# Two layers: recurrence with top-two experts, then attention with top-eight experts

A Trainium2 kernel in raw Bass, and a series of changes to it. Each change is traced through the code, then its result is given.

The kernel runs on five engine queues in raw form, ordered only by semaphores. In the first layer PE, ACT and DVE step a recurrence and work expert units in between, while Pool scatters token rows into `xs0_dram` and gathers results from `ys0_dram`. In the second layer attention runs in two halves, and between them a loop of `NBODY` = 42 bodies turns slot tiles, applies `gate1` and `down1` columns chosen by bytes of `pair_row`, masks the hidden values with `own`, and stores to `ys_dram`. Pool then gathers eight rows per token into the 16 slots of `rows_g`, and DVE adds them up during the second attention half. Much scratch is shared: `small`, `own` and the gather slots are all views of `rows_g`.

## The inputs

The reference program's inputs, by name, type and shape:

~~~text
L0_attn_x: float32 [16, 256, 128]
L0_attn_A: float32 [64, 64]
L0_attn_Bw: float32 [64, 128]
L0_attn_Bb: float32 [64]
L0_attn_Cw: float32 [128, 64]
L0_attn_Cb: float32 [128]
L0_attn_Dw: float32 [128, 128]
L0_attn_Db: float32 [128]
L0_attn_W_ih: float32 [384, 128]
L0_attn_b_ih: float32 [384]
L0_attn_W_hh: float32 [384, 128]
L0_attn_b_hh: float32 [384]
L0_attn_proj_w: float32 [128, 128]
L0_attn_proj_b: float32 [128]
L0_attn_gate_w: float32 [2, 128]
L0_attn_gate_b: float32 [2]
L0_ffn_Wr: float32 [128, 8]
L0_ffn_W1: float32 [8, 128, 512]
L0_ffn_b1: float32 [8, 512]
L0_ffn_W2: float32 [8, 512, 128]
L0_ffn_b2: float32 [8, 128]
L1_attn_wq: float32 [1024, 128]
L1_attn_bq: float32 [1024]
L1_attn_wk: float32 [1024, 128]
L1_attn_bk: float32 [1024]
L1_attn_wv: float32 [1024, 128]
L1_attn_bv: float32 [1024]
L1_attn_wo: float32 [128, 1024]
L1_attn_bo: float32 [128]
L1_ffn_router_w: float32 [160, 128]
L1_ffn_expert_bias: float32 [160]
L1_ffn_w_gate: float32 [160, 64, 128]
L1_ffn_w_down: float32 [160, 128, 64]
L1_ffn_w_gate_shared: float32 [64, 128]
L1_ffn_w_down_shared: float32 [128, 64]
~~~

## The kernel

This version passes the check below. Parts that the changes do not touch are left out, as marked.

~~~python
from contextlib import ExitStack
import numpy as np
import concourse.bass as bass
from concourse import mybir
ALU = mybir.AluOpType
ACT = mybir.ActivationFunctionType
F32 = mybir.dt.float32
BF16 = mybir.dt.bfloat16
I32 = mybir.dt.int32
F32R = mybir.dt.float32r
U8 = mybir.dt.uint8
AX_X = mybir.AxisListType.X
P = 128
B, T = 16, 256
NTOK = B * T
NT = NTOK // P
NG = NTOK // 512
E0, F0 = 8, 512
FC = F0 // P
CAP0 = int(NTOK * 1.25 / E0)
SLOTS0 = 2 * CAP0 * E0
UNITS0 = 2 * CAP0 // 256
STEPS_MOE = UNITS0 * E0 * 4
STEPS_BEFORE = 40
STEPS_RESIDENT = 0
EPS = 1e-5
HEADS, HD = 16, 64
PAIRS = HEADS // 2
E1, TOPK1, F1 = 160, 8, 64
SLOT_TILES = -(-(NTOK * TOPK1 // P + E1 // 2) // 8) * 8
SLOTS = SLOT_TILES * P
NBODY = SLOT_TILES // 8
HB = B // 2
class Count:
    def __init__(self, sem):
        self.sem, self.n = sem, 0
    def raised_by(self, ins):
        self.n += 1
        ins.then_inc(self.sem, 1)
        return self.n
def build(nc, x, gin_w, half_w, misc_w, cols, rows, b2, w1, b1, w2,
          attn_w, attn_cols, attn_rows, router, router_row, w_gate, w_down, shared_gate, shared_down,
          jcols, sel_w, iotas, out):
    with ExitStack() as ctx:
        def sb(name, shape, dt=F32):
            return ctx.enter_context(nc.sbuf_tensor(name, shape, dt))
        def bank(name):
            return ctx.enter_context(nc.psum_tensor(name, [P, 512], F32))
        def sem(name):
            return ctx.enter_context(nc.semaphore(name))
# ... lines 51 to 66 left out
        def sb(name, shape, dt=F32, stack=layer0):
            return stack.enter_context(nc.sbuf_tensor(name, shape, dt))
# ... lines 69 to 83 left out
        slots0_xT = sb("slots0_xT", [P, 256])
        slots0_y = sb("slots0_y", [P, 2, P])
        second = sb("second", [P, NT, P])
        slot_to = sb("slot_to", [P, NT, 2], I32)
# ... lines 88 to 102 left out
        def sb(name, shape, dt=F32):
            return ctx.enter_context(nc.sbuf_tensor(name, shape, dt))
        def under(name, before, shape, dt):
            with ExitStack() as stack:
                if before:
                    stack.enter_context(nc.sbuf_tensor(name + "_before", [P, before], F32))
                return stack.enter_context(nc.sbuf_tensor(name, shape, dt))
# ... lines 110 to 112 left out
        down1 = down_stack.enter_context(nc.sbuf_tensor("down1", [P, E1 // 2, P], F32))
# ... lines 114 to 128 left out
        sd_w = sb("sd_w", [F1, P])
        place8 = sb("place8", [P, NT, TOPK1])
        slot = sb("slot", [P, NT, TOPK1], I32)
        w8 = sb("w8", [P, NT, TOPK1])
        top8 = sb("top8", [P, NT, TOPK1])
        pair_row = sb("pair_row", [1, 4 * P], U8)
        edge = sb("edge", [P, SLOT_TILES])
# ... lines 136 to 141 left out
        rows_g = sb("rows_g", [P, 16, P])
        small = rows_g[:, :, :].rearrange("p n d -> p (n d)")
        rT = small[:, 0:E1]
        cnt_f, cnt_inc, cnt_even, first_odd = (small[:, E1 + E1 // 2 * k:E1 + E1 // 2 * (k + 1)] for k in range(4))
        sel_f = small[:, E1:E1 + 63]
        cnt_i = small[:, 3 * E1:3 * E1 + E1 // 2].bitcast(I32)
        rrow, offs = small[0:1, 4 * E1:5 * E1], small[:, 5 * E1:6 * E1]
        junk = small[:, 6 * E1:8 * E1].rearrange("p (k e) -> p k e", e=E1)
        par_row = small[:, 8 * E1:8 * E1 + 4 * P]
        bias_b = par_row[0:65, 0:E1 // 2].bitcast(BF16)
        bf = small[:, 8 * E1 + 4 * P:].bitcast(BF16)
        upper_b, ones_b, sel_b, tile_tot = bf[:, 0:P], bf[:, P:2 * P], bf[:, 2 * P:2 * P + 63], bf[0:NT, 320:320 + E1]
        attn_stack = ExitStack()
        def sb(name, shape, dt=F32, stack=attn_stack):
            return stack.enter_context(nc.sbuf_tensor(name, shape, dt))
# ... lines 157 to 165 left out
        rsums = sb("rsums", [P, 2, 2])
        ctx_sb = sb("ctx_sb", [P, 2, P])
        ctxT = sb("ctxT", [P, 2 * P])
        attn_stack.close()
        def sb(name, shape, dt=F32):
            return ctx.enter_context(nc.sbuf_tensor(name, shape, dt))
        slots_x = sb("slots_x", [P, 2, 512])
        slots_xT = sb("slots_xT", [P, 2, 512])
        hid = sb("hid", [P, 2, 512])
        hidT = sb("hidT", [P, 2, 512])
        own = rows_g[:, 8:16, :].rearrange("p (h s) d -> p h (s d)", h=2)
        slots_y = sb("slots_y", [P, 2, 512])
        ps_rec = [bank("ps_rec0"), bank("ps_rec1")]
        ps_up = [bank("ps_up0"), bank("ps_up1")]
        ps_y = ctx.enter_context(nc.psum_tensor("ps_y", [P, 2, 512], F32))
        ps_t = [bank("ps_t0"), bank("ps_t1")]
        ps_r, ps_n, ps_zv, ps_rows = ps_rec[0], ps_rec[1], ps_t[0], ps_t[1]
        ps_qk, ps_v, ps_s, ps_ctx, ps_o = ps_rec[0], ps_rec[1], ps_up, ps_t[0], ps_t[1]
        x_loaded = [sem(f"x_loaded{c}") for c in range(4)]
        consts_loaded = sem("consts_loaded")
        w1_loaded = [sem("w1_loaded0"), sem("w1_loaded1")]
        w2_loaded = [sem("w2_loaded0"), sem("w2_loaded1")]
        dve_done = sem("dve_done")
        centred = sem("centred")
        squared = sem("squared")
        var_ready = sem("var_ready")
        std_ready = sem("std_ready")
        xn_ready = sem("xn_ready")
        turned = sem("turned")
        xnT_ready = sem("xnT_ready")
        gin_mm = sem("gin_mm")
        gin_act = sem("gin_act")
        gin_dve = sem("gin_dve")
        biases_ready = sem("biases_ready")
        bias_rows = sem("bias_rows")
        zeros_ready = sem("zeros_ready")
        logits_ready = sem("logits_ready")
        shifted = sem("shifted")
        exps_ready = sem("exps_ready")
        onehot_ready = sem("onehot_ready")
        ranks_ready = sem("ranks_ready")
        slots0_ready = sem("slots0_ready")
        zeroed0 = sem("zeroed0")
        first_scaled = sem("first_scaled")
        scattered0 = [sem("scattered0_even"), sem("scattered0_odd")]
        gathered0 = [sem("rows0_gathered_even"), sem("rows0_gathered_odd")]
        rnn_ready = sem("rnn_ready")
        ssm_ready = sem("ssm_ready")
        r_done = sem("r_done")
        n_done = sem("n_done")
        zv_done = sem("zv_done")
        thr_ready = sem("thr_ready")
        thzv_ready = sem("thzv_ready")
        sumn_ready = sem("sumn_ready")
        cand_ready = sem("cand_ready")
        x0_in = sem("x0_in")
        x0_turned = sem("x0_turned")
        x0T_ready = sem("x0T_ready")
        y0_out = sem("y0_out")
        y0_stored = sem("y0_stored")
        up_ready = sem("up_ready")
        gelu_ready = sem("gelu_ready")
        down_done = sem("down_done")
        dve_step = sem("dve_step")
        silu_th = sem("silu_th")
        acc_final = sem("acc_final")
        y_ready = sem("y_ready")
        y_scaled = sem("y_scaled")
        y_used = sem("y_used")
        x1_ready = sem("x1_ready")
        stored = sem("stored")
        table_ready = sem("table_ready")
        attn_loaded = sem("attn_loaded")
# ... lines 239 to 284 left out
        y1_done = sem("y1_done")
        gathered = [sem(f"gathered{i}") for i in range(16)]
        x_in, x_turned, xT_ready, up1_done, silu1_done, h_turned, hT_ready, down1_done, y_out, y_stored = (
            [sem(f"{name}{h}") for h in range(2)] for name in
# ... lines 289 to 291 left out
        xs_dram = nc.dram_tensor("xs_dram", (SLOTS, P), F32, kind="Internal").ap()
        ys_dram = nc.dram_tensor("ys_dram", (SLOTS, P), F32, kind="Internal").ap()
        xs0_dram = nc.dram_tensor("xs0_dram", (SLOTS0 + 2 * NTOK, P), F32, kind="Internal").ap()
        ys0_dram = nc.dram_tensor("ys0_dram", (SLOTS0 + P, P), F32, kind="Internal").ap()
        pair_dram = nc.dram_tensor("pair_dram", (4 * P,), U8, kind="Internal").ap()
        par_dram = nc.dram_tensor("par_dram", (4 * P,), F32, kind="Internal").ap()
        block = ctx.enter_context(nc.Block())
        @block.sync
        def _(sp):
# ... lines 301 to 304 left out
            with sp.Fori(0, SLOTS0 // 1024) as i:
                sp.dma_start(xs0_dram[bass.ds(i * 1024, 1024), :].rearrange("(p r) d -> p (r d)", p=P), zeros[:, :]) \
                    .then_inc(zeroed0, 16)
            sp.dma_start(ys0_dram[SLOTS0:, :], zeros[:, 0:P]).then_inc(zeroed0, 16)
            with sp.Fori(0, SLOTS // 1024) as i:
                sp.dma_start(xs_dram[bass.ds(i * 1024, 1024), :].rearrange("(p r) d -> p (r d)", p=P), zeros[:, :]) \
                    .then_inc(zeroed, 16)
            def load_unit(g):
                sp.dma_start(slots0_x[:, :, :], xs0_dram[bass.ds(g * 256, 256), :].rearrange("(s p) d -> p s d", p=P)) \
                    .then_inc(x0_in, 16)
            for k in range(2):
# ... lines 316 to 318 left out
            with sp.Fori(0, UNITS0 * E0) as g:
                sp.wait_ge(x0_turned, g + 1)
                load_unit((g + 1) % (UNITS0 * E0))
                sp.wait_ge(y0_out, g + 2)
                sp.dma_start(ys0_dram[bass.ds(g * 256, 256), :].rearrange("(s p) d -> p s d", p=P),
                             slots0_y[:, :, :]).then_inc(y0_stored, 16)
            sp.wait_ge(x1_ready, NG)
            sp.wait_ge(x0_in, 16 * (UNITS0 * E0 + 1))
# ... lines 327 to 341 left out
            def load_slots(it, h):
                sp.dma_start(slots_x[:, h, :].rearrange("p (s d) -> p s d", d=P),
                             xs_dram[bass.ds(it * 1024 + h * 512, 512), :].rearrange("(s p) d -> p s d", p=P)) \
                    .then_inc(x_in[h], 16)
            for k in range(2):
                sp.wait_ge(scattered[k], 16 * NT * TOPK1 // 2)
            sp.wait_ge(o_evicted, HB)
            for h in range(2):
                load_slots(0, h)
                sp.wait_ge(x_turned[h], 1)
                load_slots(1, h)
                sp.sem_inc(y_stored[h], 16)
            with sp.Fori(0, NBODY) as it:
                for h in range(2):
                    sp.wait_ge(x_turned[h], it + 2)
                    load_slots((it + 2) % NBODY, h)
                for h in range(2):
                    sp.wait_ge(y_out[h], it + 2)
                    sp.dma_start(ys_dram[bass.ds(it * 1024 + h * 512, 512), :].rearrange("(s p) d -> p s d", p=P),
                                 slots_y[:, h, :].rearrange("p (s d) -> p s d", d=P)).then_inc(y_stored[h], 16)
            outd = out.rearrange("(n p) d -> p n d", p=P)
            for g in range(NG):
                sp.wait_ge(y1_done, g + 1)
                sp.dma_start(outd[:, 4 * g:4 * g + 4, :], x_tok[:, 4 * g:4 * g + 4, :]).then_inc(stored, 16)
            sp.wait_ge(stored, 16 * NG)
            sp.wait_ge(zeroed, 16 * (SLOTS // 1024))
            for h in range(2):
                sp.wait_ge(x_in[h], 16 * (NBODY + 2))
                sp.wait_ge(y_stored[h], 16 * (NBODY + 1))
        @block.gpsimd
        def _(pool):
            nc.gpsimd.memset(zeros[:, :], 0.0).then_inc(zeros_ready, 1)
            def load_expert(e):
                pool.dma_start(w1_sb[:, e % 2, :], w1[e]).then_inc(w1_loaded[e % 2], 16)
                pool.dma_start(w2_sb[:, e % 2, :, :], w2[e].rearrange("(c p) d -> p c d", p=P)) \
                    .then_inc(w2_loaded[e % 2], 16)
            load_expert(0)
            load_expert(1)
            pool.wait_ge(slots0_ready, 1)
            pool.wait_ge(zeroed0, 16 * (SLOTS0 // 1024 + 1))
            pool.wait_ge(rnn_ready, STEPS_RESIDENT + 1)
            for n in range(NT):
                for k in range(2):
                    if n:
                        pool.wait_ge(scattered0[k], 16 * n)
                    nc.gpsimd.indirect_dma_start(xs0_dram, bass.IndirectOffsetOnAxis(ap=slot_to[:, n, k:k + 1], axis=0),
                                                 xn_tok[:, n, :], None).then_inc(scattered0[k], 16)
            for e in range(2, E0):
                pool.wait_ge(down_done, 4 * UNITS0 * (e - 1))
                load_expert(e)
            for k in range(2):
                pool.wait_ge(scattered0[k], 16 * NT)
            pool.wait_ge(y0_stored, 16 * (UNITS0 * E0 + 1))
            pool.wait_ge(rnn_ready, STEPS_BEFORE + STEPS_MOE + STEPS_RESIDENT + 1)
            for n in range(NT):
                for k, dst in enumerate((xn_tok, second)):
                    if n:
                        pool.wait_ge(gathered0[k], 16 * n)
                    nc.gpsimd.indirect_dma_start(dst[:, n, :], None, ys0_dram,
                                                 bass.IndirectOffsetOnAxis(ap=slot_from[:, n, k:k + 1], axis=0)) \
                        .then_inc(gathered0[k], 16)
            pool.wait_ge(slots_ready, 1)
            pool.wait_ge(zeroed, 16 * (SLOTS // 1024))
            for n in range(NT):
                for k in range(TOPK1):
                    if n or k >= 2:
                        pool.wait_ge(scattered[k % 2], 16 * (n * (TOPK1 // 2) + k // 2))
                    nc.gpsimd.indirect_dma_start(xs_dram, bass.IndirectOffsetOnAxis(ap=slot[:, n, k:k + 1], axis=0),
                                                 xn_tok[:, n, :], None).then_inc(scattered[k % 2], 16)
            for h in range(2):
                pool.wait_ge(y_stored[h], 16 * (NBODY + 1))
            for i in range(NT * TOPK1):
                if i >= 16:
                    pool.wait_ge(acc1_used, i - 15)
                if i >= 2:
                    pool.wait_ge(gathered[(i - 2) % 16], 16 * ((i - 2) // 16 + 1))
                nc.gpsimd.indirect_dma_start(rows_g[:, i % 16, :], None, ys_dram,
                                             bass.IndirectOffsetOnAxis(
                                                 ap=slot[:, i // TOPK1, i % TOPK1:i % TOPK1 + 1], axis=0)) \
                    .then_inc(gathered[i % 16], 16)
        @block.scalar
        def _(act):
            act.dma_start(misc[:, :], misc_w).then_inc(consts_loaded, 16)
            act.dma_start(ginw[:, :], gin_w).then_inc(consts_loaded, 16)
            act.dma_start(halfw[:, :], half_w).then_inc(consts_loaded, 16)
            act.dma_start(cols_sb[:, :], cols).then_inc(consts_loaded, 16)
            act.dma_start(rows_sb[:, :], rows).then_inc(consts_loaded, 16)
            act.dma_start(b2_sb[:, :], b2.partition_broadcast(P)).then_inc(consts_loaded, 16)
            act.dma_start(b1_sb[:, :], b1).then_inc(consts_loaded, 16)
            def layer_norm(layer, scratch):
                for c in range(4):
                    act.wait_ge(centred, 4 * layer + c + 1)
                    nc.scalar.activation(scratch[:, 1024 * c:1024 * c + 1024],
                                         xn_tok[:, 8 * c:8 * c + 8, :].rearrange("p n d -> p (n d)"),
                                         ACT.Square).then_inc(squared, 1)
                act.wait_ge(var_ready, layer + 1)
                nc.scalar.activation(ln_std[:, :], ln_sq[:, :], ACT.Sqrt, bias=eps_col[:, :], scale=1.0 / P) \
                    .then_inc(std_ready, 1)
            layer_norm(0, scr2)
            for g in range(NG):
                act.wait_ge(turned, g + 1)
                nc.scalar.copy(xnT[:, 512 * g:512 * g + 512], ps_t[g % 2][:, :]).then_inc(xnT_ready, 1)
                if g == 0:
                    act.wait_ge(biases_ready, 1)
                for k in range(2):
                    act.wait_ge(gin_mm, 4 * g + k + 1)
                    nc.scalar.activation(gin[:, k, 2 * g:2 * g + 2, :],
                                         ps_up[k][:, :].rearrange("p (b t) -> p b t", b=2),
                                         ACT.Identity, bias=gin_bias[:, k:k + 1]).then_inc(gin_act, 1)
            act.wait_ge(shifted, 1)
            nc.scalar.activation(scr[:, 0:256], scr[:, 0:256], ACT.Exp).then_inc(exps_ready, 1)
            nc.scalar.activation(gate[:, :, :], gate[:, :, :], ACT.Tanh, scale=0.5).then_inc(exps_ready, 1)
            def step(t):
                act.wait_ge(r_done, t + 1)
                nc.scalar.activation(th_r[:, :], ps_r[:, 0:16], ACT.Tanh, scale=0.5).then_inc(thr_ready, 1)
                act.wait_ge(zv_done, t + 1)
                nc.scalar.activation(th_zv[:, :, :].rearrange("p k b -> p (k b)"), ps_zv[:, 0:32], ACT.Tanh,
                                     scale=0.5).then_inc(thzv_ready, 1)
                act.wait_ge(sumn_ready, t + 1)
                nc.scalar.activation(cand[:, :], sumn[:, :], ACT.Tanh, scale=0.5).then_inc(cand_ready, 1)
            def rows_out(g):
                act.wait_ge(x0_turned, g + 1)
                nc.scalar.copy(slots0_xT[:, :], ps_rows[:, 0:256]).then_inc(x0T_ready, 1)
            def unit(e, g):
                for j, chunks in enumerate(((0,), (1, 2), (3,), ())):
                    step(STEPS_BEFORE + g * 4 + j)
                    for c in chunks:
                        act.wait_ge(up_ready, g * 4 + c + 1)
                        if c >= 2:
                            act.wait_ge(down_done, g * 4 + c - 1)
                        nc.scalar.activation(h_sb[:, c % 2, :], ps_up[c % 2][:, 0:256], ACT.Gelu,
                                             bias=b1_sb[:, bass.ds(e * 4 + c, 1)]).then_inc(gelu_ready, 1)
                rows_out(g + 1)
            act.wait_ge(consts_loaded, 16 * 7)
# ... lines 476 to 505 left out
            def copy_inputs(b, x):
                nc.scalar.activation(xb[:, :], xnT[:, bass.ds((b % B) * T, T)], ACT.Identity).then_inc(xb_ready, 1)
            def inputs_high(b, x):
                nc.scalar.activation(xr[:, 0, :], xnT[:, bass.ds((b % B) * T, T)], ACT.Identity).then_inc(xr_high, 1)
            def qk_out(p, j, x, waits):
                act.wait_ge(q_mm, p + 1 + x)
                if waits:
                    act.wait_ge(scores_done, p * 2 - 2)
                nc.scalar.activation(qT[:, j % 2, 0, :], ps_qk[:, 0:T], ACT.Identity, bias=acols[:, 0, j:j + 1])
                nc.scalar.activation(kT[:, j % 2, 0, :], ps_qk[:, T:2 * T], ACT.Identity, bias=acols[:, 1, j:j + 1]) \
                    .then_inc(qk_high, 1)
            def probs_out(h, waits):
                act.wait_ge(tr_done, h + 1)
                if waits:
                    act.wait_ge(pv_done, h - 1)
                nc.scalar.copy(probsT[:, 1, :, :].rearrange("p c t -> p (c t)"), ps_y[:, 1, :]) \
                    .then_inc(pt_copied[1], 1)
            def ctx_out(p, waits):
                act.wait_ge(ctxt_done, p + 1)
                if waits:
                    act.wait_ge(out_done, p)
                nc.scalar.copy(ctxT[:, :], ps_v[:, T:2 * T]).then_inc(ctxT_ready, 1)
# ... lines 528 to 571 left out
            def xT_out(it, h):
                act.wait_ge(x_turned[h], it + 1)
                nc.scalar.copy(slots_xT[:, h, :], ps_rec[h][:, :]).then_inc(xT_ready[h], 1)
            def silu(it, h):
                act.wait_ge(up1_done[h], it + 1)
                act.wait_ge(h_turned[h], it + 1)
                nc.scalar.activation(hid[:, h, :], ps_up[h][:, :], ACT.Silu).then_inc(silu1_done[h], 1)
# ... lines 579 to 599 left out
        def _(pe):
            pe.wait_ge(consts_loaded, 16 * 7)
            def turn(g, layer=0):
                pe.wait_ge(xn_ready, 4 * layer + g // 2 + 1)
                if g >= 2:
                    pe.wait_ge(xnT_ready, NG * layer + g - 1)
                for s in range(4):
                    last = nc.tensor.transpose(ps_t[g % 2][:, 128 * s:128 * s + 128], xn_tok[:, 4 * g + s, :], ident)
                last.then_inc(turned, 1)
# ... lines 609 to 629 left out
            def keep_warm(n):
                for _ in range(n):
                    nc.tensor.matmul(ps_y[:, 1, :], warm_b[:, 0:P], warm_b[:, 0:512], start=True, stop=True)
            def input_r(t):
                nc.tensor.matmul(ps_r[:, 0:16], ident, gin[:, 0, :, t], start=True, stop=False, skip_group_check=True)
            def input_zv(t):
                nc.tensor.matmul(ps_zv[:, 0:32], ident, gin[:, 1:3, :, t], start=True, stop=False,
                                 skip_group_check=True)
# ... lines 638 to 658 left out
            def turn_rows(g):
                pe.wait_ge(x0_in, 16 * (g + 1))
                if not isinstance(g, int):
                    pe.wait_ge(x0T_ready, g)
                for s in range(2):
                    last = nc.tensor.transpose(ps_rows[:, P * s:P * s + P], slots0_x[:, s, :], ident)
                last.then_inc(x0_turned, 1)
            def up(g, ep, wbuf, j):
                if j == 0:
                    pe.wait_ge(x0T_ready, g + 1)
                    pe.wait_ge(w1_loaded[wbuf], 16 * (ep + 1))
                if j >= 2:
                    pe.wait_ge(gelu_ready, g * 4 + j - 1)
                nc.tensor.matmul(ps_up[j % 2][:, 0:256], w1_sb[:, wbuf, P * j:P * j + P], slots0_xT[:, :],
                                 start=True, stop=True).then_inc(up_ready, 1)
            def down(g, ep, wbuf, j):
                pe.wait_ge(gelu_ready, g * 4 + j + 1)
                if j == 0:
                    pe.wait_ge(w2_loaded[wbuf], 16 * (ep + 1))
                    pe.wait_ge(y0_out, g + 1)
                for s in range(2):
                    last = nc.tensor.matmul(ps_y[:, 0, P * s:P * s + P], h_sb[:, j % 2, P * s:P * s + P],
                                            w2_sb[:, wbuf, j, :], start=(j == 0 and s == 0), stop=(j == 3),
                                            skip_group_check=True)
                last.then_inc(down_done, 1)
            def unit(g, ep, wbuf):
                def last_early():
                    down(g, ep, wbuf, 2)
                    turn_rows(g + 1)
                t = STEPS_BEFORE + g * 4
                step(t, lambda: up(g, ep, wbuf, 0), lambda: up(g, ep, wbuf, 1))
                step(t + 1, lambda: up(g, ep, wbuf, 2), lambda: down(g, ep, wbuf, 0))
                step(t + 2, lambda: up(g, ep, wbuf, 3), lambda: down(g, ep, wbuf, 1))
                step(t + 3, last_early, lambda: down(g, ep, wbuf, 3))
# ... lines 693 to 757 left out
            def three_passes(dst, left, right):
                for k, (a_, b_) in enumerate(((0, 0), (0, 1), (1, 0))):
                    last = nc.tensor.matmul(dst, left[a_], right[b_], start=(k == 0), stop=(k == 2))
                return last
# ... lines 762 to 793 left out
            def turn_probs(h, p, a, waits):
                pe.wait_ge(exp_done, h * 2 + 2)
                if waits:
                    pe.wait_ge(pt_copied[a], p)
                for kc in range(2):
                    for i in range(2):
                        last = nc.tensor.transpose(ps_y[:, a, T * kc + P * i:T * kc + P * i + P],
                                                   probs[:, a, i, P * kc:P * kc + P], ident)
                last.then_inc(tr_done, 1)
# ... lines 803 to 814 left out
            def turn_ctx(p, last_v):
                pe.wait_ge(normed, p + 1)
                pe.wait_ge(v_ready, last_v)
                for i in range(2):
                    last = nc.tensor.transpose(ps_v[:, T + P * i:T + P * i + P], ctx_sb[:, i, :], ident)
                last.then_inc(ctxt_done, 1)
            def project(p, j, b_out):
                pe.wait_ge(ctxT_ready, p + 1)
                if j == 0 and b_out is not None:
                    pe.wait_ge(o_evicted, b_out)
                for i in range(2):
                    last = nc.tensor.matmul(ps_o[:, P * i:P * i + P], ctxT[:, P * i:P * i + P],
                                            aw[:, 3, P * j:P * j + P], start=(j == 0 and i == 0), stop=(j == PAIRS - 1),
                                            skip_group_check=True)
                last.then_inc(out_done, 1)
# ... lines 830 to 851 left out
                                project(p - 2, jo, None if first else b)
            def attend_half(b0, x):
                pe.wait_ge(w_split, x + 1)
                qk_mm(b0, 0, b0 * PAIRS, x)
                v_mm_(b0, 0, b0 * PAIRS, x, False)
                attend(b0, x, True)
                with pe.Fori(b0 + 1, b0 + HB) as b:
                    attend(b, x, False)
                p = (b0 + HB) * PAIRS
                turn_probs(2 * p - 1, p - 1, 1, True)
                values(2 * p - 2, p - 1, PAIRS - 1, 0, x, True)
                values(2 * p - 1, p - 1, PAIRS - 1, 1, x, True)
                for q in (p - 2, p - 1):
                    turn_ctx(q, p + 1 + x)
                    project(q, q % PAIRS, None)
            attend_half(0, 0)
            pe.wait_ge(experts_loaded, 32)
            pe.wait_ge(table_loaded, 32)
            pe.wait_ge(o_evicted, HB)
            pe.wait_ge(v_ready, HB * PAIRS + 1)
            pe.wait_ge(qk_ready, HB * PAIRS + 1)
            for h in range(2):
                pe.sem_inc(h_turned[h], 1)
            words = pair_row[:, :].bitcast(I32)
            def turn_slots(it, h):
                pe.wait_ge(x_in[h], 16 * (it + 1))
                if not isinstance(it, int):
                    pe.wait_ge(xT_ready[h], it)
                for s in range(4):
                    last = nc.tensor.transpose(ps_rec[h][:, P * s:P * s + P], slots_x[:, h, P * s:P * s + P], ident)
                last.then_inc(x_turned[h], 1)
            def turn_hidden(it, h):
                pe.wait_ge(silu1_done[h], it + 2)
                for s in range(4):
                    last = nc.tensor.transpose(ps_y[:, h, P * s:P * s + P], hid[:, h, P * s:P * s + P], ident)
                last.then_inc(h_turned[h], 1)
            for h in range(2):
                turn_slots(0, h)
            with pe.Fori(0, NBODY) as it:
                pairs = []
                for h in range(2):
                    word = pe.value_load(words[0:1, bass.ds(it * 2 + h, 1)], min_val=0, max_val=2 ** 31 - 1)
                    pairs.append([nc.s_assert_within((word // 256 ** s) % 128, 0, E1 // 2 - 1,
                                                     skip_runtime_bounds_check_because="the table holds pairs")
                                  for s in range(4)])
                    pe.wait_ge(xT_ready[h], it + 1)
                    pe.wait_ge(silu1_done[h], it + 1)
                    for s in range(4):
                        last = nc.tensor.matmul(ps_up[h][:, P * s:P * s + P], slots_xT[:, h, P * s:P * s + P],
                                                gate1[:, bass.ds(pairs[h][s] * P, P)], start=True, stop=True)
                    last.then_inc(up1_done[h], 1)
                turn_hidden(it, 0)
                turn_slots(it + 1, 0)
                turn_hidden(it, 1)
                turn_slots(it + 1, 1)
                for h in range(2):
                    pe.wait_ge(hT_ready[h], it + 1)
                    pe.wait_ge(y_out[h], it + 1)
                    for s in range(4):
                        last = nc.tensor.matmul(ps_t[h][:, P * s:P * s + P], hidT[:, h, P * s:P * s + P],
                                                down1[:, :, :].rearrange("p k n -> p (k n)")[
                                                    :, bass.ds(pairs[h][s] * P, P)], start=True, stop=True)
                    last.then_inc(down1_done[h], 1)
            for g in range(NG):
                if g >= 2:
                    pe.wait_ge(shared_ready, g - 1)
                nc.tensor.matmul(ps_y[0:F1, g % 2, :], sg_w[:, :], xnT[:, 512 * g:512 * g + 512],
                                 start=True, stop=True).then_inc(shared_mm, 1)
            pe.wait_ge(shared_ready, NG)
            for h in range(2):
                pe.wait_ge(y_stored[h], 16 * (NBODY + 1))
                pe.wait_ge(xT_ready[h], NBODY + 1)
                pe.wait_ge(y_out[h], NBODY + 1)
                pe.wait_ge(x_in[h], 16 * (NBODY + 2))
            attend_half(HB, 1)
            pe.wait_ge(o_evicted, B)
            for g in range(NG):
                if g >= 2:
                    pe.wait_ge(y1_ready, g - 1)
                for s in range(4):
                    n = 4 * g + s
                    last = nc.tensor.matmul(ps_y[:, g % 2, P * s:P * s + P], hsT[0:F1, P * n:P * n + P], sd_w[:, :],
                                            start=True, stop=True)
                last.then_inc(shared_y, 1)
        @block.vector
        def _(dve):
            steps = Count(dve_done)
            def chain(ins):
                dve.wait_ge(dve_done, steps.raised_by(ins))
            def across(col, shape):
                return col.unsqueeze(len(shape) - 1).to_broadcast(shape)
            V = nc.vector
# ... lines 944 to 981 left out
            def s3(a, k):
                return scr[:, a:a + NT * k].rearrange("p (n e) -> p n e", e=k)
# ... lines 984 to 1062 left out
            def unit(e, g):
                for j in range(4):
                    step(STEPS_BEFORE + g * 4 + j)
                dve.wait_ge(down_done, g * 4 + 4)
                dve.wait_ge(y0_stored, 16 * (g + 1))
                V.tensor_tensor(slots0_y[:, :, :], ps_y[:, 0, 0:256].rearrange("p (s d) -> p s d", d=P),
                                b2_sb[:, bass.ds(e * P, P)].unsqueeze(1).to_broadcast([P, 2, P]), ALU.add) \
                    .then_inc(y0_out, 1)
            with dve.Fori(0, STEPS_BEFORE // 4) as u:
# ... lines 1072 to 1125 left out
            def mark(n):
                dve.wait_ge(top_found, n + 1)
                V.match_replace(out=place[:, n, :], in_to_replace=top8[:, n, :], in_values=comb[:, n, :],
                                imm_value=-1.0).then_inc(marked, 1)
# ... lines 1130 to 1155 left out
            def placed(n):
                dve.wait_ge(place_read, n + 1)
                V.tensor_tensor(place[:, n, :], place[:, n, :], chosen[:, n, :], ALU.mult).then_inc(place_ready, 1)
            def places_of(n):
                dve.wait_ge(place_ready, n + 1)
                return V.max(place8[:, n, :], place[:, n, :])
# ... lines 1162 to 1192 left out
            def weights_of(n, k):
                if not (isinstance(n, int) and n == 0 and k < 2):
                    dve.wait_ge(weights_done, n * TOPK1 + k - 1)
                V.scalar_tensor_tensor(out=junk[:, k % 2, :], in0=place[:, n, :], scalar=place8[:, n, k:k + 1],
                                       in1=comb[:, n, :], op0=ALU.is_equal, op1=ALU.mult,
                                       accum_out=w8[:, n, k:k + 1]).then_inc(weights_done, 1)
            def add_row(m, t4, k):
                n = m * 4 + t4
                dve.wait_ge(gathered[(t4 % 2) * 8 + k], 16 * (m * 2 + t4 // 2 + 1))
                row = rows_g[:, (t4 % 2) * 8 + k, :]
                if k == 0:
# ... lines 1204 to 1208 left out
            def inputs_low(b, x):
                dve.wait_ge(xr_high, b + 1 + x)
                V.tensor_tensor(xr[:, 1, :], xnT[:, bass.ds((b % B) * T, T)], xr[:, 0, :].bitcast(F32), ALU.subtract) \
                    .then_inc(xr_ready, 1)
            def qk_low(p, j, x):
                dve.wait_ge(qk_high, p + 1 + x)
                for k, dst in enumerate((qT, kT)):
                    last = V.scalar_tensor_tensor(out=dst[:, j % 2, 1, :], in0=ps_qk[:, T * k:T * k + T],
                                                  scalar=acols[:, k, j:j + 1], in1=dst[:, j % 2, 0, :].bitcast(F32),
                                                  op0=ALU.add, op1=ALU.subtract)
                last.then_inc(qk_ready, 1)
            def values_out(p, j, x, waits):
                dve.wait_ge(v_mm, p + 1 + x)
                if waits:
                    dve.wait_ge(pv_done, p * 2 - 2)
                V.tensor_tensor(v_sb[:, j % 2, :, :], ps_v[:, 0:2 * P].rearrange("p (i d) -> p i d", i=2),
                                arows[:, P * j:P * j + P].unsqueeze(1).to_broadcast([P, 2, P]), ALU.add) \
                    .then_inc(v_ready, 1)
            def probs_out(h, waits):
                dve.wait_ge(tr_done, h + 1)
                if waits:
                    dve.wait_ge(pv_done, h - 1)
                V.tensor_copy(probsT[:, 0, :, :].rearrange("p c t -> p (c t)"), ps_y[:, 0, :]).then_inc(pt_copied[0], 1)
# ... lines 1232 to 1241 left out
            def output_out(b):
                dve.wait_ge(out_done, b * PAIRS + PAIRS)
                V.tensor_tensor(att[:, bass.ds(b * 2, 2), :], ps_o[:, 0:2 * P].rearrange("p (i d) -> p i d", i=2),
                                arows[:, HEADS * HD:].unsqueeze(1).to_broadcast([P, 2, P]), ALU.add) \
                    .then_inc(o_evicted, 1)
# ... lines 1247 to 1249 left out
                    for a in range(2):
                        dve.wait_ge(scores_done, p * 2 + a + 1)
                        V.tensor_reduce(negmax[:, a, :], ps_s[a][:, :].rearrange("p (i t) -> p i t", i=2), AX_X,
                                        ALU.max, negate=True).then_inc(max_ready, 1)
                    for k in range(4):
                        if x == 0:
                            weights_of(b * 4 + j // 2, j % 2 * 4 + k)
                        else:
                            add_row(b - HB, j // 2, j % 2 * 4 + k)
                    probs_out(p * 2, not (first and j == 0))
                    qk_low(p + 1, (j + 1) % PAIRS, x)
                    if j == PAIRS - 2:
                        inputs_low(b + 1, x)
                    values_out(p + 1, (j + 1) % PAIRS, x, not (first and j == 0))
                    if j == 1 and not first:
                        output_out(b - 1)
                    if not (first and j == 0):
                        normalise(p - 1, (j - 1) % PAIRS, not (first and j == 1))
            def attend_half(b0, x):
                inputs_low(b0, x)
                qk_low(b0 * PAIRS, 0, x)
                values_out(b0 * PAIRS, 0, x, False)
                attend(b0, x, True)
                with dve.Fori(b0 + 1, b0 + HB) as b:
                    attend(b, x, False)
                p = (b0 + HB) * PAIRS
                normalise(p - 1, (p - 1) % PAIRS, True)
                output_out(b0 + HB - 1)
            attend_half(0, 0)
            dve.wait_ge(weights_done, NT * TOPK1)
            chain(V.tensor_tensor(w8[:, :, :], w8[:, :, :], across(ln_mean[:, :], [P, NT, TOPK1]), ALU.mult))
            chain(V.tensor_scalar(w8[:, :, :], w8[:, :, :], 2.5, None, ALU.mult))
            dve.wait_ge(table_loaded, 32)
            chain(V.tensor_copy(edge[0:F1, :], par_row[0:F1, 0:SLOT_TILES]))
            chain(V.tensor_scalar(edge[F1:P, :], par_row[F1:P, 0:SLOT_TILES], -1.0, 0.5, ALU.mult, ALU.add))
            dve.sem_inc(y_out[1], 1)
            with dve.Fori(0, NBODY) as it:
                for h in range(2):
                    V.tensor_tensor(own[:, h, :].rearrange("p (s n) -> p s n", n=P),
                                    slot_iota.unsqueeze(1).to_broadcast([P, 4, P]),
                                    edge[:, bass.ds(it * 8 + h * 4, 4)].unsqueeze(2).to_broadcast([P, 4, P]),
                                    ALU.is_lt).then_inc(own_ready, 1)
                for h in range(2):
                    dve.wait_ge(h_turned[h], it + 2)
                    dve.wait_ge(own_ready, it * 2 + h + 1)
                    V.tensor_tensor(hidT[:, h, :], ps_y[:, h, :], own[:, h, :], ALU.mult).then_inc(hT_ready[h], 1)
                dve.wait_ge(down1_done[1], it + 1)
                dve.wait_ge(y_stored[1], 16 * (it + 1))
                V.tensor_copy(slots_y[:, 1, :], ps_t[1][:, :]).then_inc(y_out[1], 1)
            V.tensor_copy(w_qk_high[1], w_qk_high[0]).then_inc(w_split, 1)
            dve.wait_ge(w_split, 2)
            attend_half(HB, 1)
            for g in range(NG):
                q = slice(4 * g, 4 * g + 4)
                dve.wait_ge(shared_y, g + 1)
                dve.wait_ge(acc1_used, 32 * g + 32)
                V.tensor_tensor(xn_tok[:, q, :], xn_tok[:, q, :],
                                ps_y[:, g % 2, :].rearrange("p (n d) -> p n d", d=P), ALU.add).then_inc(y1_ready, 1)
            for g in range(NG):
                q = slice(4 * g, 4 * g + 4)
                dve.wait_ge(y1_silu, g + 1)
                chain(V.tensor_tensor(xn_tok[:, q, :], xn_tok[:, q, :], att[:, q, :], ALU.mult))
                V.tensor_tensor(x_tok[:, q, :], x_tok[:, q, :], xn_tok[:, q, :], ALU.add).then_inc(y1_done, 1)
def kernel(**inputs):
    import concourse.bacc as _bacc
    from concourse.bass_utils import run_bass_kernel_spmd as _run
    I = {k: np.asarray(v) for k, v in inputs.items()}
    f = np.float32
    def padT(w):
        m = np.zeros((P, P), w.dtype)
        m[:w.shape[1], :w.shape[0]] = w.T
        return m
    wih, whh = I["L0_attn_W_ih"], I["L0_attn_W_hh"]
# ... lines 1323 to 1327 left out
    desc = np.tile(np.arange(8, 0, -1, dtype=f)[None], (P, 1))
    slot_base = np.tile(np.array([e * 2 * CAP0 + k * CAP0 - 1 for k in range(2) for e in range(E0)], f)[None], (P, 1))
# ... lines 1330 to 1338 left out
    arrays = {
# ... lines 1340 to 1350 left out
        "jcols": np.arange(4 * P, dtype=f).reshape(P, 4), "sel_w": np.tile(np.eye(63, dtype=f)[31], (P, 1)),
        "iotas": np.concatenate([np.arange(P, dtype=f)[None] * np.where(np.arange(P) < F1, 1, -1).astype(f)[:, None],
                                 np.tile(np.arange(E1 // 2, dtype=f)[None], (P, 1))], 1),
# ... lines 1354 to 1356 left out
    aps = {k: nc.dram_tensor(k, v.shape, mybir.dt.from_np(v.dtype), kind="ExternalInput").ap()
           for k, v in arrays.items()}
    out = nc.dram_tensor("out", (NTOK, P), F32, kind="ExternalOutput").ap()
# ... lines 1360 to 1363 left out
~~~

## The check

Each version is built for the chip and then run in the instruction-level simulator with its race detector on. The run must end, and the outputs must be finite and agree with the reference within bounds. A version can fail by a data race (a PSUM bank conflict among them), a semaphore race, a deadlock, NaN or inf, wrong values, a read of memory that it has not written, or a refusal by the build. The simulator fills memory that was never written with NaN and refuses most reads of bytes that still belong to an earlier tile.

## Change 1, to the kernel above

~~~diff
--- before.py
+++ after.py
@@ -413,8 +413,8 @@
             for i in range(NT * TOPK1):
                 if i >= 16:
                     pool.wait_ge(acc1_used, i - 15)
-                if i >= 2:
-                    pool.wait_ge(gathered[(i - 2) % 16], 16 * ((i - 2) // 16 + 1))
+                if i >= 3:
+                    pool.wait_ge(gathered[(i - 3) % 16], 16 * ((i - 3) // 16 + 1))
                 nc.gpsimd.indirect_dma_start(rows_g[:, i % 16, :], None, ys_dram,
                                              bass.IndirectOffsetOnAxis(
                                                  ap=slot[:, i // TOPK1, i % TOPK1:i % TOPK1 + 1], axis=0)) \
@@ -885,6 +885,11 @@
                 for s in range(4):
                     last = nc.tensor.transpose(ps_y[:, h, P * s:P * s + P], hid[:, h, P * s:P * s + P], ident)
                 last.then_inc(h_turned[h], 1)
+            next_word = [pe.alloc_register(f"next_word{h}") for h in range(2)]
+            def load_word(it, h):
+                pe.reg_load(next_word[h], words[0:1, bass.ds(it * 2 + h, 1)])
+            for h in range(2):
+                load_word(0, h)
             for h in range(2):
                 turn_slots(0, h)
             with pe.Fori(0, NBODY) as it:
@@ -894,6 +899,7 @@
                     pairs.append([nc.s_assert_within((word // 256 ** s) % 128, 0, E1 // 2 - 1,
                                                      skip_runtime_bounds_check_because="the table holds pairs")
                                   for s in range(4)])
+                for h in range(2):
                     pe.wait_ge(xT_ready[h], it + 1)
                     pe.wait_ge(silu1_done[h], it + 1)
                     for s in range(4):
@@ -901,8 +907,10 @@
                                                 gate1[:, bass.ds(pairs[h][s] * P, P)], start=True, stop=True)
                     last.then_inc(up1_done[h], 1)
                 turn_hidden(it, 0)
+                load_word(it + 1, 0)
                 turn_slots(it + 1, 0)
                 turn_hidden(it, 1)
+                load_word(it + 1, 1)
                 turn_slots(it + 1, 1)
                 for h in range(2):
                     pe.wait_ge(hT_ready[h], it + 1)
~~~

The gather loop in `gpsimd` now waits on the transfer three places back instead of two, and PE takes both words before the gate matmuls and also loads `next_word` registers one iteration ahead. Two things are to be checked: whether every word that `load_word(it + 1, h)` reads lies in written bytes of `pair_row`, and whether each gather in flight has its own `rows_g` slot and `gathered` semaphore.

`pair_row` is `[1, 4 * P]` in U8, so `words` has 128 entries. With `NBODY` = 42 the last trip has `it` = 41, and `load_word(it + 1, h)` reads index 84 or 85, while the body's `value_load` stops at 83. `pair_dram`, `jcols` and `pair_row` all hold 512 entries, beyond the 336 of `SLOT_TILES`, and `pe.wait_ge(table_loaded, 32)` stands before every load. By these sizes words 84 and 85 are table bytes too, and the matmuls still take their columns from `word`.

Gather i writes `rows_g[:, i % 16, :]` and raises `gathered[i % 16]`. Pool has then waited for gather i - 3, number `(i - 3) // 16 + 1` on its semaphore, so only i - 2, i - 1 and i are in flight.

The Trainium skill's page "DMA: Bandwidth & Descriptors" asks for one semaphore per transfer in flight. Gather i - 16, the previous user of that semaphore, was awaited at turn i - 13, and `pool.wait_ge(acc1_used, i - 15)` frees its slot. Three transfers have three slots and three semaphores.

Verdict: it passes the check.

Result: the version passed the check.

## Change 2, on top of change 1

~~~diff
--- before.py
+++ after.py
@@ -895,7 +895,7 @@
             with pe.Fori(0, NBODY) as it:
                 pairs = []
                 for h in range(2):
-                    word = pe.value_load(words[0:1, bass.ds(it * 2 + h, 1)], min_val=0, max_val=2 ** 31 - 1)
+                    word = pe.snap(next_word[h], min_val=0, max_val=2 ** 31 - 1)
                     pairs.append([nc.s_assert_within((word // 256 ** s) % 128, 0, E1 // 2 - 1,
                                                      skip_runtime_bounds_check_because="the table holds pairs")
                                   for s in range(4)])
@@ -907,10 +907,8 @@
                                                 gate1[:, bass.ds(pairs[h][s] * P, P)], start=True, stop=True)
                     last.then_inc(up1_done[h], 1)
                 turn_hidden(it, 0)
-                load_word(it + 1, 0)
                 turn_slots(it + 1, 0)
                 turn_hidden(it, 1)
-                load_word(it + 1, 1)
                 turn_slots(it + 1, 1)
                 for h in range(2):
                     pe.wait_ge(hT_ready[h], it + 1)
~~~

PE now takes each word by `pe.snap(next_word[h], ...)` instead of a `value_load`, and the two `load_word(it + 1, h)` calls in the loop body are removed. Two things are to be checked: whether `next_word[h]` holds the word of iteration `it` at each `snap`, and whether `pairs[h]` keeps that iteration's values through the matmuls into `ps_t[h]`.

`next_word[h]` is written by `pe.reg_load` inside `load_word`, and after the diff the only calls are `load_word(0, h)` for h = 0 and 1, ahead of `with pe.Fori(0, NBODY) as it:`. They read words 0 and 1. The body takes `pe.snap(next_word[h], ...)` on each of 42 trips, but no `load_word` is left inside the loop. Body `it` handles tiles it * 8 to it * 8 + 7 and needs words it * 2 and it * 2 + 1. At `it` = 1 the snaps return words 0 and 1 where 2 and 3 are needed, and so on up to 82 and 83.

`pairs[h]` is built once per body and used both for `gate1` and for `down1`, with no load in between, so it is steady through the matmuls into `ps_t[h]`; what it holds is the first body's choice.

Eight bytes name at most 8 of the `E1 // 2` = 80 pairs, so at least 72 pairs are never applied. `slots_x` and `edge` do advance with `it`, so rows of later tiles pass through the wrong experts' weights. All indices stay legal and the waits are unchanged, so the run ends with finite but wrong outputs.

Verdict: it gives wrong values.

Result: the version gave wrong values.

~~~text
output 0 (16, 256, 128): relative error 1.154e+00 (under 2e-2 is asked for); farthest at (10, 10, 72): -173.03550720214844 for -4.8669352531433105
~~~

## Change 3, to the kernel above

~~~diff
--- before.py
+++ after.py
@@ -199,6 +199,7 @@
         biases_ready = sem("biases_ready")
         bias_rows = sem("bias_rows")
         zeros_ready = sem("zeros_ready")
+        paused = sem("paused")
         logits_ready = sem("logits_ready")
         shifted = sem("shifted")
         exps_ready = sem("exps_ready")
@@ -377,6 +378,9 @@
                     .then_inc(w2_loaded[e % 2], 16)
             load_expert(0)
             load_expert(1)
+            pauses = Count(paused)
+            def rest(where):
+                pool.wait_ge(paused, pauses.raised_by(nc.gpsimd.memset(where, 0.0)))
             pool.wait_ge(slots0_ready, 1)
             pool.wait_ge(zeroed0, 16 * (SLOTS0 // 1024 + 1))
             pool.wait_ge(rnn_ready, STEPS_RESIDENT + 1)
@@ -384,6 +388,7 @@
                 for k in range(2):
                     if n:
                         pool.wait_ge(scattered0[k], 16 * n)
+                    rest(slots0_y[:, :, :].rearrange("p s d -> p (s d)"))
                     nc.gpsimd.indirect_dma_start(xs0_dram, bass.IndirectOffsetOnAxis(ap=slot_to[:, n, k:k + 1], axis=0),
                                                  xn_tok[:, n, :], None).then_inc(scattered0[k], 16)
             for e in range(2, E0):
@@ -406,6 +411,7 @@
                 for k in range(TOPK1):
                     if n or k >= 2:
                         pool.wait_ge(scattered[k % 2], 16 * (n * (TOPK1 // 2) + k // 2))
+                    rest(small[:, 1792:2048])
                     nc.gpsimd.indirect_dma_start(xs_dram, bass.IndirectOffsetOnAxis(ap=slot[:, n, k:k + 1], axis=0),
                                                  xn_tok[:, n, :], None).then_inc(scattered[k % 2], 16)
             for h in range(2):
~~~

Before each scatter into `xs0_dram` and `xs_dram`, Pool now zeroes a scratch region, `slots0_y` or `small[:, 1792:2048]`, and waits for that memset on `paused`. Two things are to be checked: whether every memset of `slots0_y` is ordered before the first write by `unit` on DVE, and whether every memset of `small[:, 1792:2048]` is ordered before DVE's writes of `own`.

Each memset of `slots0_y` is awaited on `paused` before Pool issues the scatter behind it. DVE's write in `unit` waits for `down_done`, and the rows behind that come through `load_unit` from the `xs0_dram` those scatters fill. The passing kernel already has those loads after the scatters, so the 64 memsets come before the first unit's write.

`small[:, 1792:2048]` is a part of `rows_g`. `own` is `rows_g[:, 8:16, :]`, columns 1024 to 2047, and `own[:, 1, :]` is 1536 to 2047, so its last 256 columns are the memset's target. Pool zeroes them 256 times, up to n = 31. Only `rest` waits on `paused`, and that is Pool waiting for itself.

DVE comes to its loop past `dve.wait_ge(weights_done, NT * TOPK1)` and `dve.wait_ge(table_loaded, 32)`, which count DVE's weights and table loads. SP waits for `scattered[k]` before `load_slots`, but that chain reaches DVE only at `dve.wait_ge(h_turned[h], it + 2)`, after both `own` writes of body 0. The write of `own[:, 1, :]` is unordered against Pool's late memsets, a data race that can zero the mask.

Verdict: it fails with a data race.

Result: the version failed with a data race.

~~~text
RaceCondition: Single-core race (core 0)
WRITE(rows_g) without proper synchronization with prior op WRITE(rows_g) which is Pool instruction #716, but this WRITE is only synchronized with Pool instructions through #136.
Prior Instruction I-2391 :  PL Memset wait:S[scattered_odd]>=2000 out=[dt.float32@rows_g_set+1792:[[2048, 128], [1, 256]]] mode=Const constant=0  update:S[paused]++1
Current Instruction I-11088 : DVE TensorTensor out=[dt.float32@rows_g_set+1536:[[2048, 128], [1, 512]]] in=[dt.float32@iota_set:[[208, 128], [0, 4], [1, 128]], dt.float32@edge_set:R[DVE_tmp_11093][[336, 128], [1, 4], [0, 128]]] op=AluOpType.is_lt  update:S[own_ready]++1
~~~

## Change 4, to the kernel above

~~~diff
--- before.py
+++ after.py
@@ -199,6 +199,7 @@
         biases_ready = sem("biases_ready")
         bias_rows = sem("bias_rows")
         zeros_ready = sem("zeros_ready")
+        paused = sem("paused")
         logits_ready = sem("logits_ready")
         shifted = sem("shifted")
         exps_ready = sem("exps_ready")
@@ -377,6 +378,9 @@
                     .then_inc(w2_loaded[e % 2], 16)
             load_expert(0)
             load_expert(1)
+            pauses = Count(paused)
+            def rest(where):
+                pool.wait_ge(paused, pauses.raised_by(nc.gpsimd.memset(where, 0.0)))
             pool.wait_ge(slots0_ready, 1)
             pool.wait_ge(zeroed0, 16 * (SLOTS0 // 1024 + 1))
             pool.wait_ge(rnn_ready, STEPS_RESIDENT + 1)
@@ -384,6 +388,7 @@
                 for k in range(2):
                     if n:
                         pool.wait_ge(scattered0[k], 16 * n)
+                    rest(slots0_y[:, :, :].rearrange("p s d -> p (s d)"))
                     nc.gpsimd.indirect_dma_start(xs0_dram, bass.IndirectOffsetOnAxis(ap=slot_to[:, n, k:k + 1], axis=0),
                                                  xn_tok[:, n, :], None).then_inc(scattered0[k], 16)
             for e in range(2, E0):
@@ -1283,6 +1288,7 @@
             chain(V.tensor_copy(edge[0:F1, :], par_row[0:F1, 0:SLOT_TILES]))
             chain(V.tensor_scalar(edge[F1:P, :], par_row[F1:P, 0:SLOT_TILES], -1.0, 0.5, ALU.mult, ALU.add))
             dve.sem_inc(y_out[1], 1)
+            dve.wait_ge(paused, NT * (2 + TOPK1))
             with dve.Fori(0, NBODY) as it:
                 for h in range(2):
                     V.tensor_tensor(own[:, h, :].rearrange("p (s n) -> p s n", n=P),
~~~

Pool now zeroes `slots0_y` before each scatter into `xs0_dram`, waiting on `paused`, and DVE waits for a count on `paused` before its `NBODY` loop. Two things are to be checked: whether every memset of `slots0_y` is ordered before the first write by `unit` on DVE, and whether `paused` reaches the `NT * (2 + TOPK1)` that DVE awaits.

`rest(slots0_y...)` raises `paused` and Pool waits for the new count before issuing its scatter into `xs0_dram`. DVE's first write of `slots0_y` follows `dve.wait_ge(down_done, g * 4 + 4)`, whose rows are loaded by `load_unit` out of `xs0_dram`. The passing kernel has those loads behind the scatters, so the memsets precede that write and the first place holds.

`paused` is new, and only `rest` raises it, by 1 per call. The one call stands in the loop over n in `range(NT)` and k in `range(2)`, which gives 32 * 2 = 64. DVE awaits `NT * (2 + TOPK1)` = 32 * 10 = 320, so 256 increments have no source.

DVE stops before its `NBODY` loop and never writes `hidT`. PE then stands at `pe.wait_ge(hT_ready[h], it + 1)` with 0 of 1, so no `down1` matmul reaches `ps_t[0]`. SP cannot get `y_out[0]` to 2 and stores no body. Pool needs 16 * 43 = 688 on `y_stored[0]` and has the 16 of `sp.sem_inc`. Pool's remaining code is the gather loop, without a `rest`, so the wait never ends: deadlock.

Verdict: it deadlocks.

Result: the version deadlocked.

~~~text
DeadlockException: Deadlock detected!
simulate(): machine quiescent with 5 timeline(s) still parked — deadlock:
  The program has branches, so an instruction said to be still to come may never run.
  Core 0: DVE is stuck at I-10566 (RegisterMove, just before kernel.py:1294): paused (Sem123) is 64 and must be >= 320. Everything found on this core that adds to it has run; PL I-603 (Memset, kernel.py:383) is the last in program order.
  Core 0: SP is stuck at I-11610 (FusedRegOps, just before kernel.py:361): y_out0 (Sem244) is 1 and must be >= 2. ACT I-4038 (TensorCopy, kernel.py:594) would add 1, but comes 1 instruction after I-4036, where ACT is stuck.
[cut]
~~~

## Change 5, to the kernel above

~~~diff
--- before.py
+++ after.py
@@ -199,6 +199,7 @@
         biases_ready = sem("biases_ready")
         bias_rows = sem("bias_rows")
         zeros_ready = sem("zeros_ready")
+        paused = sem("paused")
         logits_ready = sem("logits_ready")
         shifted = sem("shifted")
         exps_ready = sem("exps_ready")
@@ -377,6 +378,9 @@
                     .then_inc(w2_loaded[e % 2], 16)
             load_expert(0)
             load_expert(1)
+            pauses = Count(paused)
+            def rest(where):
+                pool.wait_ge(paused, pauses.raised_by(nc.gpsimd.memset(where, 0.0)))
             pool.wait_ge(slots0_ready, 1)
             pool.wait_ge(zeroed0, 16 * (SLOTS0 // 1024 + 1))
             pool.wait_ge(rnn_ready, STEPS_RESIDENT + 1)
@@ -406,6 +410,7 @@
                 for k in range(TOPK1):
                     if n or k >= 2:
                         pool.wait_ge(scattered[k % 2], 16 * (n * (TOPK1 // 2) + k // 2))
+                    rest(small[:, 1792:2048])
                     nc.gpsimd.indirect_dma_start(xs_dram, bass.IndirectOffsetOnAxis(ap=slot[:, n, k:k + 1], axis=0),
                                                  xn_tok[:, n, :], None).then_inc(scattered[k % 2], 16)
             for h in range(2):
@@ -1283,6 +1288,7 @@
             chain(V.tensor_copy(edge[0:F1, :], par_row[0:F1, 0:SLOT_TILES]))
             chain(V.tensor_scalar(edge[F1:P, :], par_row[F1:P, 0:SLOT_TILES], -1.0, 0.5, ALU.mult, ALU.add))
             dve.sem_inc(y_out[1], 1)
+            dve.wait_ge(paused, NT * (2 + TOPK1))
             with dve.Fori(0, NBODY) as it:
                 for h in range(2):
                     V.tensor_tensor(own[:, h, :].rearrange("p (s n) -> p s n", n=P),
~~~

Pool now zeroes `small[:, 1792:2048]` before each scatter into `xs_dram`, waiting on `paused`, and DVE waits for a count on `paused` before its `NBODY` loop. Two things are to be checked: whether the memsets raise `paused` to the `NT * (2 + TOPK1)` that DVE awaits, and whether all uses of the `bf` views in those columns are ordered before the first memset.

Only `rest` raises `paused`, by 1 per memset, and its single call stands in the scatter into `xs_dram`, under `for n in range(NT):` and `for k in range(TOPK1):`. That is 32 * 8 = 256 increments. `dve.wait_ge(paused, NT * (2 + TOPK1))` asks for 32 * 10 = 320. Once the last memset is done the count stays 64 short.

DVE therefore never enters its `NBODY` loop, and `hT_ready[0]` stays 0. PE waits for 1 there before the `down1` matmuls, so those matmuls never reach `ps_t[0]`. SP waits for `y_out[0]` to reach 2 and stores no body. Pool, past all its scatters, waits for `y_stored[0]` at 16 * (42 + 1) = 688 and holds the 16 from `sp.sem_inc(y_stored[h], 16)`. Behind that wait Pool has only gathers and no `rest`, so nobody can raise `paused` again.

As to the `bf` views, the lines that use them are left out, but the first memset stands behind `pool.wait_ge(slots_ready, 1)`, the line that releases the finished `slot` indices. That order concerns the bytes in those columns and adds nothing to `paused`. The run stops in a deadlock.

Verdict: it deadlocks.

Result: the version deadlocked.

~~~text
DeadlockException: Deadlock detected!
simulate(): machine quiescent with 5 timeline(s) still parked — deadlock:
  The program has branches, so an instruction said to be still to come may never run.
  Core 0: DVE is stuck at I-10950 (RegisterMove, just before kernel.py:1294): paused (Sem123) is 256 and must be >= 320. Everything found on this core that adds to it has run; PL I-2287 (Memset, kernel.py:383) is the last in program order.
  Core 0: SP is stuck at I-11994 (FusedRegOps, just before kernel.py:361): y_out0 (Sem244) is 1 and must be >= 2. ACT I-4422 (TensorCopy, kernel.py:594) would add 1, but comes 1 instruction after I-4420, where ACT is stuck.
[cut]
~~~
